# A change to a kernel

A Trainium2 kernel in raw Bass. Each change is traced through the code before it is run; then its result is given, and at the end why.

## The inputs

From the reference program:

~~~python
kernel_name = 'mk_adaln_d1_jaxref_r8_d3ca7a'
~~~

The reference program's inputs, by name, type and shape:

~~~text
L0_attn_x: float32 [4, 512, 128]
L0_attn_Wq: float32 [128, 128]
L0_attn_bq: float32 [128]
L0_attn_Wk: float32 [128, 128]
L0_attn_bk: float32 [128]
L0_attn_Wv: float32 [128, 128]
L0_attn_bv: float32 [128]
L0_ffn_gate_w: float32 [128, 8]
L0_ffn_gate_b: float32 [8]
L0_ffn_w1: float32 [8, 128, 256]
L0_ffn_b1: float32 [8, 256]
L0_ffn_w2: float32 [8, 128, 256]
L0_ffn_b2: float32 [8, 256]
L0_ffn_wg: float32 [8, 256, 256]
L0_ffn_bg: float32 [8, 256]
L0_ffn_w3: float32 [8, 256, 128]
L0_ffn_b3: float32 [8, 128]
L0_c: float32 [4, 128]
L0_wmod: float32 [128, 768]
~~~

## The kernel

This version passes the check below. Parts that the changes do not touch are left out, as marked.

~~~python
from contextlib import ExitStack
import concourse.bass as bass
from concourse import mybir
ALU = mybir.AluOpType
ACT = mybir.ActivationFunctionType
AX_X = mybir.AxisListType.X
F32 = mybir.dt.float32
F32R = mybir.dt.float32r
BF16 = mybir.dt.bfloat16
I32 = mybir.dt.int32
U32 = mybir.dt.uint32
P = 128
NEG = -1e30
EPS = 1e-5
def adaln_block(nc, x_in, wq_in, bq_in, wk_in, bk_in, wv_in, bv_in, gate_w_in, gate_b_in,
                w1_in, b1_in, w2_in, b2_in, wg_in, bg_in, w3_in, b3_in, c_in, wmod_in, out):
    B, T, D = x_in.shape
    E, _, F = w1_in.shape
    assert D == P and T % P == 0 and E == 8 and F == 2 * P
    J = T // P
    NB = B * J
    FC = F // P
    K2 = 2
    NR = NB * K2
    NT = (B * T * K2) // P + E - 1
    EARLY = (2 * T * K2 - E * (P - 1) + P - 1) // P
    LATER = NT - EARLY
    XR, YR, HELD = 12, 6, 8
    NBIAS = 3 * F + D
    SCALE = 1.0 / float(D) ** 0.5
    SCORE_AT = [0, 512, 1024, 896]
    SCORES = 1280
    assert J == 4 and T == 512
    gate_rows = nc.dram_tensor("gate_rows", (B, 2, D), F32).ap()
    CAP = B * T + P
    RW = D + 2
    AT_P, AT_TO = D, D + 1
    xs_rows = nc.dram_tensor("xs_rows", (E * CAP + P, RW), F32).ap()
    y_rows = nc.dram_tensor("y_rows", (NR * P, D), F32).ap()
    x_v = x_in.rearrange("b (j p) d -> p b j d", p=P)
    out_v = out.rearrange("b (j p) d -> p b j d", p=P)
    y_v = y_rows.rearrange("(n p) d -> p n d", p=P)
    col = lambda v: v.rearrange("(p a) -> p a", a=1)
    row = lambda v: v.rearrange("(a n) -> a n", a=1)
    with ExitStack() as ctx:
        def sb(name, shape, dt=F32):
            return ctx.enter_context(nc.sbuf_tensor(name, shape, dt))
        def sem(name):
            return ctx.enter_context(nc.semaphore(name))
        psum = ctx.enter_context(nc.psum_tensor("psum", [P, 8, 512], F32))
        scores_ps = psum[:, 4:7, :].rearrange("p a n -> p (a n)")
        tiny = 320
        ident = sb("ident", [P, P])
        ident_bf = sb("ident_bf", [P, P], BF16)
        causal = sb("causal", [P, P], BF16)
        before = sb("before", [P, P], BF16)
        ones_bf = sb("ones_bf", [P, P], BF16)
        ones = sb("ones", [P, P])
# ... lines 59 to 66 stand in the diff
        c_t = sb("c_t", [P, B])
        wmod = sb("wmod", [P, 6 * D])
        wqk = sb("wqk", [P, 2, P])
        wqk_hi = sb("wqk_hi", [P, 2, P], F32R)
        wqk_lo = sb("wqk_lo", [P, 2, P], F32R)
        wv = sb("wv", [P, P])
        bqk = sb("bqk", [P, 2])
        bv_bc = sb("bv_bc", [P, P])
        gate_w = sb("gate_w", [P, E])
# ... lines 76 to 79 left out
        BIAS_AT = W3_AT + FC * D
        REC = BIAS_AT + NBIAS
        rec = sb("rec", [P, E, REC], F32R)
# ... lines 83 to 86 left out
        gb = sb("gb", [P, B, P])
# ... lines 88 to 96 left out
        norms = sb("norms", [P, 2, 2, J, P])
        xn, xn2 = norms[:, 0], norms[:, 1]
        ht = sb("ht", [P, T])
        ht_hi = sb("ht_hi", [P, T], F32R)
        ht_lo = sb("ht_lo", [P, T], F32R)
        qk_hi = sb("qk_hi", [P, 2, T], F32R)
        qk_lo = sb("qk_lo", [P, 2, T], F32R)
# ... lines 104 to 110 left out
        att = sb("att", [P, J, P])
        rows = sb("rows", [P, 2, J, K2, RW])
        h2t = sb("h2t", [P, T])
        logits = sb("logits", [P, NB, E])
        topv = sb("topv", [P, NB, E])
        topi = sb("topi", [P, NB, E], U32)
        topf = sb("topf", [P, NB, K2])
        gap = sb("gap", [P, NB])
        gap_e = sb("gap_e", [P, NB])
        den = sb("den", [P, NB])
        chosen = sb("chosen", [P, NB, K2, E])
        member = sb("member", [P, B + 1, J + 2, E], BF16)
# ... lines 123 to 145 stand in the diff
        xt = sb("xt", [P, 2, 2 * P], F32R)
        x12 = h2t
        z = ht[:, 0:F]
        zt_hi = ht_hi[:, :].rearrange("p (n f) -> p n f", n=2)
        zt_lo = ht_lo[:, :].rearrange("p (n f) -> p n f", n=2)
        s = ht[:, F:2 * F]
        st = sb("st", [P, 2, F])
        y1 = sb("y1", [P, P])
        y = sb("y", [P, YR, P])
# ... lines 155 to 217 left out
        gap_e_ready = sem("gap_e_ready")
        prob_ready = sem("prob_ready")
        pos_ready = sem("pos_ready")
        pad_ready = sem("pad_ready")
        ranks_taken = sem("ranks_taken")
        row_to_ready = sem("row_to_ready")
        total_ready_i = sem("total_ready_i")
        te_ready = sem("te_ready")
        routed = [sem(f"routed{b}") for b in range(B)]
# ... lines 227 to 232 stand in the diff
        m_xt_ps = sem("m_xt_ps")
        m_xt = sem("m_xt")
        m_xt_lo = sem("m_xt_lo")
        m_up_ps = sem("m_up_ps")
        m_x12 = sem("m_x12")
        m_z = sem("m_z")
        m_zt_ps = sem("m_zt_ps")
        m_zt_hi = sem("m_zt_hi")
        m_zt_lo = sem("m_zt_lo")
        m_g_ps = sem("m_g_ps")
        m_bg = sem("m_bg")
        m_s = sem("m_s")
        m_st_ps = sem("m_st_ps")
        m_st = sem("m_st")
        m_y_ps = sem("m_y_ps")
        m_y1 = sem("m_y1")
        m_y = sem("m_y")
        y_loaded = [sem(f"y_loaded{b}") for b in range(B)]
# ... lines 251 to 263 stand in the diff
            es = slice(n % NCH * CH, n % NCH * CH + CH)
            full = raw[:, :].rearrange("p (e n) -> p e n", e=E)[:, es]
# ... lines 266 to 271 stand in the diff
            sp.dma_start(c_sb[:], c_in).then_inc(c_loaded, 16)
            sp.dma_start(x[:, 0], x_v[:, 0]).then_inc(x_loaded[0], 16)
            sp.dma_start(wmod[:], wmod_in).then_inc(wmod_loaded, 16)
            for b in range(1, B):
                sp.dma_start(x[:, b], x_v[:, b]).then_inc(x_loaded[b], 16)
            for n, w in enumerate((wq_in, wk_in)):
                sp.dma_start(wqk[:, n], w).then_inc(wqkv_loaded, 16)
            sp.dma_start(wv[:], wv_in).then_inc(wqkv_loaded, 16)
            with nc.allow_non_contiguous_dma("one value to each partition"):
                for n, w in enumerate((bq_in, bk_in)):
                    sp.dma_start(bqk[:, n:n + 1], col(w)).then_inc(small_loaded, 16)
            sp.dma_start(bv_bc[:], row(bv_in).to_broadcast([P, D])).then_inc(small_loaded, 16)
            sp.dma_start(gate_w[:], gate_w_in).then_inc(small_loaded, 16)
            sp.dma_start(gate_b[:], row(gate_b_in).to_broadcast([P, E])).then_inc(small_loaded, 16)
            sp.wait_ge(gates_ready, 1)
            sp.dma_start(gate_rows, gates[:]).then_inc(gates_stored, 16)
            raw12 = raw[:, :].rearrange("p (e t f) -> p e t f", e=E, t=2)
            for n in range(NCH):
                es = slice(n * CH, n * CH + CH)
                for t, w in enumerate((w1_in, w2_in)):
                    sp.dma_start(raw12[:, es, t], w[es].rearrange("e h f -> h e f")).then_inc(w_loaded[n], 16)
            sp.wait_ge(gates_stored, 16)
            for n, g in enumerate((ga, gb)):
                sp.dma_start(g[:], gate_rows[:, n].unsqueeze(0).to_broadcast([P, B, D])).then_inc(gates_loaded, 16)
            at = BIAS_AT
            for b_in in (b1_in, b2_in, bg_in, b3_in):
                n = b_in.shape[1]
                sp.dma_start(rec[:, :, at:at + n].bitcast(F32), b_in.unsqueeze(0).to_broadcast([P, E, n])) \
                    .then_inc(bias_loaded, 16)
                at += n
            w3_v = w3_in.rearrange("e (c p) d -> p c e d", c=FC)
            for n in range(FC):
                sp.dma_start(w3[:, :, n * D:n * D + D], w3_v[:, n]).then_inc(w3_loaded, 16)
            rawg = raw[:, :].rearrange("p (a g) -> p a g", g=F)
            wg_v = wg_in.rearrange("e (c p) g -> p (e c) g", c=FC)
            for n in range(NCH):
                half = slice(n * CH * FC, (n + 1) * CH * FC)
                sp.wait_ge(w_lo_ready, n + 1)
# ... lines 310 to 315 stand in the diff
            for t in range(NT):
                if t == EARLY:
                    sp.wait_ge(total_ready_i, 1)
                    for e in range(E):
                        end = sp.value_load(total_i[0:1, e:e + 1], min_val=0, max_val=E * CAP)
                        sp.dma_start(xs_rows[bass.ds(end, P)], pad[:]).then_inc(padded, 16)
                    sp.wait_ge(te_ready, 2)
                    sp.wait_ge(spare_stored, 16)
# ... lines 324 to 344 stand in the diff
            def done(ins):
                steps[0] += 1
                ins.then_inc(const_step, 1)
                pool.wait_ge(const_step, steps[0])
            nc.gpsimd.memset(eps_col[:], EPS)
            nc.gpsimd.memset(ones[:], 1.0)
            done(nc.gpsimd.memset(ident[:], 0.0))
            done(nc.gpsimd.affine_select(out=ident[:], in_=ident[:], compare_op=ALU.not_equal, fill=1.0, base=0,
                                         pattern=[[-1, P]], channel_multiplier=1))
            nc.gpsimd.memset(ones_bf[:], 1.0)
            done(nc.gpsimd.memset(causal[:], 0.0))
            done(nc.gpsimd.tensor_copy(ident_bf[:], ident[:]))
            nc.gpsimd.affine_select(out=causal[:], in_=causal[:], compare_op=ALU.is_ge, fill=NEG, base=0,
                                    pattern=[[1, P]], channel_multiplier=-1)
            nc.gpsimd.affine_select(out=before[:], in_=ones_bf[:], compare_op=ALU.is_gt, fill=0.0, base=0,
                                    pattern=[[1, P]], channel_multiplier=-1).then_inc(consts_ready, 1)
# ... lines 361 to 369 stand in the diff
            def weights_lo(n):
                pool.wait_ge(w_hi_ready, n + 1)
                full, hi, lo = weights(n)
                for e in range(CH):
                    for c in range(2):
                        half = slice(c * F, c * F + F)
                        ins = nc.gpsimd.tensor_tensor(lo[:, e, half], full[:, e, half], hi[:, e, half].bitcast(F32),
                                                      ALU.subtract)
                ins.then_inc(w_lo_ready, 1)
            counts = [0]
            def refine1(first, last, ready):
                rows = slice(first * J, last * J)
# ... lines 382 to 389 left out
                then(nc.gpsimd.tensor_scalar(even, mv1[:, :, 1], EPS, None, ALU.add))
                then(nc.gpsimd.tensor_tensor(odd, even, guess, ALU.mult))
                then(nc.gpsimd.tensor_tensor(even, odd, guess, ALU.mult))
                then(nc.gpsimd.tensor_scalar(odd, even, -0.5, 1.5, ALU.mult, ALU.add))
                then(nc.gpsimd.tensor_tensor(rstd[:, 0, rows], odd, guess, ALU.mult))
                then(nc.gpsimd.tensor_tensor(even, mv1[:, :, 0], rstd[:, 0, rows], ALU.mult))
                then(nc.gpsimd.tensor_scalar(nmr[:, 0, rows], even, -1.0, None, ALU.mult))
            def normalise1(b):
                if b >= 2:
                    pool.wait_ge(xt_ps_ready, b - 1)
                for j in range(J):
                    n = b * J + j
                    ins = nc.gpsimd.tensor_scalar(xn[:, b % 2, j], x[:, b, j], rstd[:, 0, n:n + 1], nmr[:, 0, n:n + 1],
                                             ALU.mult, ALU.add)
# ... lines 404 to 409 left out
            def row_to(b):
                if b >= 2:
                    pool.wait_ge(routed[b - 2], 16 * J * K2)
                at = rows[:, b % 2].rearrange("p j k w -> p (j k) w")[:, :, AT_TO].bitcast(I32)
                nc.gpsimd.iota(at, pattern=[[P, J * K2]], base=b * J * K2 * P, channel_multiplier=1) \
                    .then_inc(row_to_ready, 1)
            def send(b):
                pool.wait_ge(pos_ready, b + 1)
# ... lines 418 to 420 left out
                for j in range(J):
                    for k in range(K2):
                        n = (b * J + j) * K2 + k
# ... lines 424 to 435 left out
            for t in range(NT):
                pool.wait_ge(m_y, t + 1)
                nc.gpsimd.indirect_dma_start(
                    y_rows, bass.IndirectOffsetOnAxis(xg[:, t % XR, AT_TO:AT_TO + 1].bitcast(U32), axis=0),
                    y[:, t % YR], None, bounds_check=NR * P - 1, oob_is_err=False).then_inc(scattered[t % YR], 16)
        class Expert:
# ... lines 442 to 445 left out
            def load(self, t):
                if 0 <= t < NT:
                    if t == 0:
                        self.engine.wait_ge(first_ready, 2)
                    if t == EARLY:
                        self.engine.wait_ge(te_ready, 2)
                    reg = self.regs[t % HELD]
                    at = te_a[0:1, t:t + 1] if t < EARLY else te[0:1, t - EARLY:t - EARLY + 1]
                    self.engine.reg_load(reg, at)
                    self.held[t] = self.engine.snap(reg, min_val=0, max_val=(E - 1) * REC)
            def cut(self, t, at, size):
                return rec_all[:, bass.ds(self.held[t] + at, size)]
        has = lambda t: 0 <= t < NT
        @block.scalar
        def _(act):
# ... lines 461 to 496 left out
            def guess2(b):
                act.wait_ge(var2_ready, b + 1)
                rsqrt_guess(1, slice(b * J, b * J + J), rs2_ready)
# ... lines 500 to 508 left out
            def h2t_take(b):
                act.wait_ge(x2t_ps_ready, b + 1)
                ac(h2t[:], psum[:, turned2_in(b)], ACT.Identity, bias=mod_t[:, 2, b:b + 1], scale=mod_t[:, 3, b:b + 1]) \
                    .then_inc(h2t_ready, 1)
            def h2_take(b):
                act.wait_ge(h2_ps_ready, b + 1)
                if b >= 2:
                    act.wait_ge(routed[b - 2], 16 * J * K2)
                ac(rows[:, b % 2, :, :, 0:D],
                   psum[:, 0].rearrange("p (j d) -> p j d", j=J).unsqueeze(2).to_broadcast([P, J, K2, D]),
                   ACT.Copy).then_inc(h2_ready, 1)
            def gap_exp(b):
                act.wait_ge(gap_ready, b + 1)
                blocks = slice(b * J, b * J + J)
                ac(gap_e[:, blocks], gap[:, blocks], ACT.Exp).then_inc(gap_e_ready, 1)
            def guess1(first, last, ready):
                act.wait_ge(var1_ready, ready)
                rsqrt_guess(0, slice(first * J, last * J), rs1_ready)
# ... lines 527 to 566 left out
            for i in range(NT + 5):
# ... lines 568 to 571 left out
                if has(i - 5):
                    t = i - 5
                    act.wait_ge(m_y1, t + 1)
                    if t >= YR:
                        act.wait_ge(scattered[t % YR], 16 * (t // YR))
                    ac(y[:, t % YR], y1[:], ACT.Copy, scale=xg[:, t % XR, AT_P:AT_P + 1]).then_inc(m_y, 1)
                expert.load(i)
                if has(i - 1):
                    act.wait_ge(m_zt_ps, i)
                    ac(zt_hi[:, (i - 1) % 2], psum[:, ZT, 0:F], ACT.Copy).then_inc(m_zt_hi, 1)
                if has(i + 2):
                    xt_round(i + 2)
                if has(i - 3):
                    act.wait_ge(m_st_ps, i - 2)
                    ac(st[:, (i - 3) % 2], psum[:, ST, 0:F], ACT.Copy).then_inc(m_st, 1)
# ... lines 587 to 592 stand in the diff
            steps = [0]
            def done(ins):
                steps[0] += 1
                ins.then_inc(dve_step, 1)
                dve.wait_ge(dve_step, steps[0])
            def over_j(t, b):
                return t[:, b].unsqueeze(1).to_broadcast([P, J, P])
            def variances(layer, blocks, done_sem):
                for n in blocks:
# ... lines 602 to 606 left out
            def refine_begin(layer, b, rs_ready):
                rows = slice(b * J, b * J + J)
                guess, even, odd = rs0[:, layer, rows], newton_a[:, layer, rows], newton_b[:, layer, rows]
                dve.wait_ge(rs_ready, b + 1)
                done(vec.scalar_tensor_tensor(out=even, in0=mv[:, layer, rows, 1], scalar=EPS, in1=guess,
                                              op0=ALU.add, op1=ALU.mult))
                done(vec.scalar_tensor_tensor(out=odd, in0=even, scalar=-0.5, in1=guess, op0=ALU.mult, op1=ALU.mult))
            def refine_end(layer, b):
                rows = slice(b * J, b * J + J)
                guess, odd = rs0[:, layer, rows], newton_b[:, layer, rows]
                done(vec.scalar_tensor_tensor(out=rstd[:, layer, rows], in0=odd, scalar=1.5, in1=guess,
                                              op0=ALU.add, op1=ALU.mult))
                return vec.scalar_tensor_tensor(out=nmr[:, layer, rows], in0=mv[:, layer, rows, 0], scalar=-1.0,
                                                in1=rstd[:, layer, rows], op0=ALU.mult, op1=ALU.mult)
            def ht_rest(b):
                dve.wait_ge(ht_ready, b + 1)
                vec.tensor_tensor(ht_lo[:], ht[:], ht_hi[:].bitcast(F32), ALU.subtract).then_inc(ht_lo_ready, 1)
            def qk_rest(b):
                for n in range(2):
                    dve.wait_ge(qk_hi_ready, 2 * b + n + 1)
                    vec.scalar_tensor_tensor(out=qk_lo[:, n], in0=psum[:, 1 + n], scalar=bqk[:, n:n + 1],
                                             in1=qk_hi[:, n].bitcast(F32), op0=ALU.add, op1=ALU.subtract) \
                        .then_inc(qk_lo_ready, 1)
            def v_take(b):
# ... lines 631 to 633 left out
                vec.tensor_tensor(v[:, b % 2], psum[:, 3].rearrange("p (j d) -> p j d", j=J),
                                  bv_bc[:].unsqueeze(1).to_broadcast([P, J, P]), ALU.add).then_inc(v_ready, 1)
            def logits_take(b):
                dve.wait_ge(logits_ps_ready, b + 1)
                blocks = slice(b * J, b * J + J)
                vec.tensor_tensor(logits[:, blocks], psum[:, 7, 0:J * E].rearrange("p (j e) -> p j e", e=E),
                                  gate_b[:].unsqueeze(1).to_broadcast([P, J, E]), ALU.add).then_inc(logits_ready, 1)
# ... lines 641 to 647 left out
                done(vec.tensor_copy(topf[:, blocks], topi[:, blocks, 0:K2]))
                if b == 0:
                    dve.wait_ge(iota_ready, 1)
                done(vec.tensor_tensor(chosen[:, blocks],
                                       iota_f[:, 0:E].unsqueeze(1).unsqueeze(1).to_broadcast([P, J, K2, E]),
                                       topf[:, blocks].unsqueeze(3).to_broadcast([P, J, K2, E]), ALU.is_equal))
                vec.tensor_tensor(member[:, b, 1:J + 1], chosen[:, blocks, 0], chosen[:, blocks, 1], ALU.add) \
                    .then_inc(member_ready, 1)
                vec.tensor_tensor(gap[:, blocks], topv[:, blocks, 1], topv[:, blocks, 0], ALU.subtract) \
                    .then_inc(gap_ready, 1)
                dve.wait_ge(member_ready, 2 * b + 1)
                with nc.allow_low_precision("counts of at most 136 are whole numbers that bf16 holds"):
                    vec.tensor_reduce(member[:, b + 1, 0], member[:, b, 0:J + 1].rearrange("p n e -> p e n"),
                                      AX_X, ALU.add).then_inc(member_ready, 1)
            def positions(b):
# ... lines 663 to 670 stand in the diff
                done(vec.tensor_tensor(pos_c[:], chosen[:, blocks],
                                       ranks[:, 0:J].unsqueeze(2).to_broadcast([P, J, K2, E]), ALU.mult))
                at = pos_i[:, b * J * K2:(b + 1) * J * K2].rearrange("p (n k) -> p n k", k=K2)
                with nc.allow_low_precision("a row's number is a whole number below 2 ** 24"):
                    vec.tensor_reduce(at, pos_c[:], AX_X, ALU.add).then_inc(pos_ready, 1)
            def probs(b):
                dve.wait_ge(gap_e_ready, b + 1)
                blocks = slice(b * J, b * J + J)
                if b >= 2:
                    dve.wait_ge(routed[b - 2], 16 * J * K2)
                p0, p1 = rows[:, b % 2, :, 0, AT_P], rows[:, b % 2, :, 1, AT_P]
                done(vec.tensor_scalar(den[:, blocks], gap_e[:, blocks], 1.0, None, ALU.add))
                done(vec.reciprocal(p0, den[:, blocks]))
# ... lines 684 to 697 stand in the diff
                vec.scalar_tensor_tensor(out=rb_a[:], in0=te_n, scalar=float(CAP), in1=rb_n,
# ... lines 699 to 706 stand in the diff
            variances(0, range(0, J), var1_ready)
            dve.wait_ge(var1_ready, 1)
            refine_begin(0, 0, rs1_ready)
            done(refine_end(0, 0))
            for j in range(J):
                ins = vec.tensor_scalar(xn[:, 0, j], x[:, 0, j], rstd[:, 0, j:j + 1], nmr[:, 0, j:j + 1],
                                        ALU.mult, ALU.add)
            ins.then_inc(xn_ready, 1)
            dve.wait_ge(mod_ps, 1)
            done(vec.tensor_copy(mod_t[:], psum[:, 3, 0:4 * B].rearrange("p (n b) -> p n b", b=B)))
            for n in (1, 3):
                ins = vec.tensor_scalar(mod_t[:, n], mod_t[:, n], 1.0, None, ALU.add)
# ... lines 719 to 724 left out
            vec.tensor_tensor(wqk_lo[:], wqk[:], wqk_hi[:].bitcast(F32), ALU.subtract).then_inc(wqk_ready, 1)
# ... lines 726 to 728 left out
            done(vec.tensor_scalar(gate_sign[:], g_ps, 0.0, 2.0, ALU.is_ge, ALU.mult))
            done(vec.scalar_tensor_tensor(out=gates[:], in0=gate_sign[:], scalar=-1.0, in1=g_ps,
                                          op0=ALU.add, op1=ALU.mult))
            done(vec.tensor_scalar(gates[:], gates[:], 0.25, None, ALU.max))
            vec.scalar_tensor_tensor(out=gates[:], in0=gate_sign[:], scalar=-1.0, in1=gates[:],
                                     op0=ALU.add, op1=ALU.mult).then_inc(gates_ready, 1)
# ... lines 735 to 740 left out
            for b in range(B + 2):
                if b < B:
                    dve.wait_ge(scores_ready, b + 1)
                    vec.reduce_max(mx[:], scores_ps[:, 0:SCORES], AX_X).then_inc(mx_ready, 1)
# ... lines 745 to 748 left out
                if b < B:
                    dve.wait_ge(mx_t_ready, b + 1)
                    vec.reduce_max(gmx[:], psum[0:1, 6, tiny:tiny + P], AX_X).then_inc(gmx_ready, 1)
                if 1 <= b <= B:
                    refine_end(1, b - 1).then_inc(norm2_ready, 1)
                if b == B:
                    dve.wait_ge(norm2_ready, B)
                    dve.wait_ge(x2t_ps_ready, B - 2)
                    for n in range(NB - J, NB):
                        ins = vec.tensor_scalar(xn2[:, (B - 1) % 2, n % J], x[:, B - 1, n % J], rstd[:, 1, n:n + 1],
                                                nmr[:, 1, n:n + 1], ALU.mult, ALU.add)
                    ins.then_inc(xn2_ready, 1)
                if b < B:
                    dve.wait_ge(gmx_bc_ready, b + 1)
                    vec.tensor_scalar(nbias[:], psum[:, 6, tiny:tiny + 1], -SCALE, None, ALU.mult) \
# ... lines 764 to 779 left out
                if b < B:
# ... lines 781 to 783 left out
                    dve.wait_ge(pv_ready, b + 1)
                    vec.scalar_tensor_tensor(out=att[:], in0=psum[:, 7].rearrange("p (j d) -> p j d", j=J),
                                             scalar=rinv[:, 0:1], in1=over_j(ga, b), op0=ALU.mult, op1=ALU.mult) \
                        .then_inc(att_ready, 1)
                    dve.wait_ge(att_ready, b + 1)
                    vec.tensor_tensor(x[:, b], att[:], x[:, b], ALU.add).then_inc(x1_ready, 1)
                    dve.wait_ge(x1_ready, b + 1)
                    variances(1, range(b * J, b * J + J), var2_ready)
                if b == 2 or b >= B:
# ... lines 793 to 826 stand in the diff
            xt_rest(1)
            expert.load(0)
            for i in range(NT + 4):
                if has(i):
                    b12 = expert.cut(i, BIAS_AT, 2 * F).bitcast(F32)
                    dve.wait_ge(m_up_ps, i + 1)
                    if i >= 1:
                        dve.wait_ge(m_z, i)
                    vec.tensor_tensor(x12[:], psum[:, UP], b12, ALU.add).then_inc(m_x12, 1)
                expert.load(i + 1)
                if has(i):
# ... lines 838 to 840 left out
                    vec.tensor_tensor(z, x12[:, 0:F], x12[:, F:2 * F], ALU.mult).then_inc(m_z, 1)
                if has(i - 1):
                    n = (i - 1) % 2
                    dve.wait_ge(m_zt_hi, i)
                    vec.tensor_tensor(zt_lo[:, n], psum[:, ZT, 0:F], zt_hi[:, n].bitcast(F32), ALU.subtract) \
                        .then_inc(m_zt_lo, 1)
                if has(i + 2):
                    xt_rest(i + 2)
                if has(i - 4):
                    t = i - 4
                    b3 = expert.cut(t, BIAS_AT + 3 * F, D).bitcast(F32)
                    dve.wait_ge(m_y_ps, t + 1)
# ... lines 853 to 868 stand in the diff
            def split_product(acc, w_hi, w_lo, m_hi, m_lo, masked=False):
                mm(acc, w_hi, m_hi, start=True, stop=False)
                if masked:
                    mm(acc[:, 0:P], ident_bf[:], causal[:], start=False, stop=False, skip_group_check=True)
                mm(acc, w_hi, m_lo, start=False, stop=False)
                return mm(acc, w_lo, m_hi, start=False, stop=True)
            pe.wait_ge(silu_c_done, 1)
            pe.wait_ge(consts_ready, 1)
            nc.tensor.transpose(psum[:, 7, 0:B], cs[:], ident[0:B, 0:B]).then_inc(c_t_ps, 1)
            pe.wait_ge(c_t_ready, 1)
            pe.wait_ge(wmod_loaded, 16)
            for n, part in enumerate((0, 1, 3, 4)):
                ins = mm(psum[:, 3, n * B:n * B + B], wmod[:, part * D:part * D + D], c_t[:], start=True, stop=True)
            ins.then_inc(mod_ps, 1)
            def turn_x(b):
                pe.wait_ge(xn_ready, b + 1)
                for j in range(J):
                    ins = nc.tensor.transpose(psum[:, 0, j * P:j * P + P], xn[:, b % 2, j], ident[:])
# ... lines 887 to 903 left out
            def scores(b):
# ... lines 905 to 909 left out
                for i in range(J):
                    n = T - i * P
# ... lines 912 to 914 left out
                    ks, qs = slice(i * P, i * P + P), slice(i * P, T)
# ... lines 916 to 918 left out
            def turn_max(b):
                pe.wait_ge(mx_ready, b + 1)
                nc.tensor.transpose(psum[0:1, 6, tiny:tiny + P], mx[:], ident[:]).then_inc(mx_t_ready, 1)
            def spread_max(b):
                pe.wait_ge(gmx_ready, b + 1)
                mm(psum[:, 6, tiny:tiny + 1], ones[0:1, :], gmx[:], start=True, stop=True).then_inc(gmx_bc_ready, 1)
            def values(b):
                pe.wait_ge(exp_done, b + 1)
                mm(psum[:, 6, tiny:tiny + 1], ones[:], rowsum[:], start=True, stop=True).then_inc(total_ready, 1)
# ... lines 928 to 932 left out
                for j in range(J):
                    if b == B - 1 and j == J - 1:
                        rank(b - 2)
                    for i in range(j + 1):
                        at = SCORE_AT[i] + (j - i) * P
                        ins = mm(psum[:, 7, j * P:j * P + P], ex[:, at:at + P], v[:, b % 2, i],
                                 start=(i == 0), stop=(i == j))
                ins.then_inc(pv_ready, 1)
            def turn_x2(b):
# ... lines 942 to 948 left out
                for j in range(J):
                    ins = nc.tensor.transpose(psum[:, turned2_in(b), j * P:j * P + P], xn2[:, b % 2, j], ident[:])
                ins.then_inc(x2t_ps_ready, 1)
            def gate(b):
# ... lines 953 to 956 left out
                for j in range(J):
                    ins = mm(psum[:, 7, j * E:j * E + E], h2t[:, j * P:j * P + P], gate_w[:], start=True, stop=True)
                ins.then_inc(logits_ps_ready, 1)
            def turn_h2(b):
# ... lines 961 to 964 left out
                for j in range(J):
                    ins = nc.tensor.transpose(psum[:, 0, j * P:j * P + P], h2t[:, j * P:j * P + P], ident[:])
                ins.then_inc(h2_ps_ready, 1)
            def rank(b):
                pe.wait_ge(member_ready, 2 * b + 1)
                pe.wait_ge(v_ready, B)
                if b >= 1:
                    pe.wait_ge(pos_ready, b)
                at = psum[:, 3, 0:(J + 1) * E]
                mm(at, before[:], member[:, b, 1:J + 2].rearrange("p n e -> p (n e)"), start=True, stop=False)
                for n in range(J):
                    mm(at[:, (n + 1) * E:], ones_bf[:],
                       member[:, b, n + 1].unsqueeze(1).to_broadcast([P, J - n, E]), start=False, stop=False,
                       skip_group_check=True)
                mm(at, ones_bf[:], member[:, b, 0].unsqueeze(1).to_broadcast([P, J + 1, E]),
                   start=False, stop=True).then_inc(ranks_ready, 1)
            turn_x(0)
            for n, part in enumerate((2, 5)):
                ins = mm(psum[0:B, 4, n * D:n * D + D], c_t[:], wmod[:, part * D:part * D + D], start=True, stop=True)
# ... lines 984 to 1018 left out
            def turn_rows(t):
                pe.wait_ge(xg_loaded[t % XR], 16 * (t // XR + 1))
                if t >= 1:
                    pe.wait_ge(m_xt_lo, t)
                nc.tensor.transpose(psum[:, XT, 0:P], xg[:, t % XR, 0:D], ident[:]).then_inc(m_xt_ps, 1)
            expert = Expert(pe)
            mm(psum[:, G, 0:F], ones_bf[:], before[:].unsqueeze(1).to_broadcast([P, FC, P]), start=True, stop=True) \
# ... lines 1026 to 1032 left out
            for i in range(NT + 4):
# ... lines 1034 to 1039 left out
                if has(i - 1):
# ... lines 1041 to 1043 left out
                    for c in range(FC):
                        ins = nc.tensor.transpose(psum[:, ZT, c * P:c * P + P], z[:, c * P:c * P + P], ident[:])
# ... lines 1046 to 1049 left out
                if has(i - 3):
                    t = i - 3
                    pe.wait_ge(m_s, t + 1)
                    for c in range(FC):
                        ins = nc.tensor.transpose(psum[:, ST, c * P:c * P + P], s[:, c * P:c * P + P], ident[:])
                    ins.then_inc(m_st_ps, 1)
                if has(i - 2):
# ... lines 1057 to 1060 left out
                    for c in range(FC):
                        hi, lo = (zt[:, t % 2, c * P:c * P + P] for zt in (zt_hi, zt_lo))
                        w_hi, w_lo = (expert.cut(t, at + c * F, F) for at in (WG_HI, WG_LO))
                        mm(acc, hi, w_hi, start=False, stop=False, skip_group_check=True)
                        mm(acc, lo, w_hi, start=False, stop=False, skip_group_check=True)
                        ins = mm(acc, hi, w_lo, start=False, stop=(c == FC - 1), skip_group_check=True)
                    ins.then_inc(m_g_ps, 1)
                if has(i - 4):
                    t = i - 4
                    pe.wait_ge(m_st, t + 1)
                    if t >= 1:
                        pe.wait_ge(m_y1, t)
                    acc = psum[:, Y, 0:P]
                    for c in range(FC):
# ... lines 1075 to 1080 stand in the diff
_OUTS = [((4, 512, 128), 'float32')]
def kernel(**inputs):
    import numpy as _np
    import concourse.bacc as _bacc
    from concourse import mybir as _mybir
    from concourse.bass_utils import run_bass_kernel_spmd as _run
    nc = _bacc.Bacc("TRN2", target_bir_lowering=False, num_devices=1)
    arrays, args = {}, []
    for name in _INS:
# ... lines 1090 to 1099 left out
~~~

## The check

Each version is built for the chip and then run in the instruction-level simulator with its race detector on. The run must end, and the outputs must be finite and agree with the reference within bounds. A version can fail by a data race, a semaphore race, a deadlock, NaN or inf, wrong values, a read of memory that it has not written, or a refusal by the build. The simulator fills memory that was never written with NaN and refuses most reads of bytes that still belong to an earlier tile.

## Change 1, to the kernel above

~~~diff
--- before.py
+++ after.py
@@ -59,8 +59,9 @@
         eps_col = sb("eps_col", [P, 1])
         iota_i = sb("iota_i", [P, P], I32)
         iota_f = sb("iota_f", [P, P])
-        base_i = sb("base_i", [1, E], I32)
-        first_i = sb("first_i", [P, E], I32)
+        base_i = sb("base_i", [P, E], I32)
+        first_i = sb("first_i", [P, 3, E], I32)
+        part_i = sb("part_i", [P, 1], I32)
         pad = sb("pad", [P, RW])
         c_sb = sb("c_sb", [B, P])
         cs = sb("cs", [B, P])
@@ -123,23 +124,32 @@
         pos_c = sb("pos_c", [P, J, K2, E])
         pos_i = sb("pos_i", [P, NR], I32)
         total_i = sb("total_i", [1, E], I32)
-        cnt_i = sb("cnt_i", [1, E], I32)
-        base_f = sb("base_f", [1, E])
-        tiles_i = sb("tiles_i", [1, E], I32)
-        tiles_f = sb("tiles_f", [1, E])
-        tiles_to = sb("tiles_to", [1, E])
-        te_cmp = sb("te_cmp", [1, LATER, E])
-        te_at = sb("te_at", [1, LATER, E])
-        te_f = sb("te_f", [1, LATER])
+        cnt_i = sb("cnt_i", [P, 3, E], I32)
+        tiles_i = sb("tiles_i", [P, 3, E], I32)
+        base_f = sb("base_f", [P, E])
+        tile_base = sb("tile_base", [P, 3, E])
+        part_f = sb("part_f", [P, 1])
+        expert_step = sb("expert_step", [P, 3 * E])
+        full_i = sb("full_i", [P, E], I32)
+        full_f = sb("full_f", [P, E])
+        full_to = sb("full_to", [P, E])
+        room = sb("room", [P, E])
+        te_cmp = sb("te_cmp", [1, EARLY, E])
+        te_at = sb("te_at", [1, EARLY, E])
+        te_f = sb("te_f", [1, EARLY])
+        rb_f = sb("rb_f", [1, EARLY])
+        bound = sb("bound", [P, 4, E])
+        runs = sb("runs", [P, 3 * E])
+        run_to = sb("run_to", [P, 3 * E])
+        run_at = sb("run_at", [P, 3 * E + 1])
+        run_step = sb("run_step", [P, 3 * E])
+        run_sum = sb("run_sum", [P, 1])
+        slot_at = sb("slot_at", [P, 1])
+        slot_i = sb("slot_i", [1, LATER], I32)
+        rb_i = sb("rb_i", [1, LATER], I32)
+        te_i = sb("te_i", [1, LATER], I32)
         te = sb("te", [1, LATER], I32)
-        rb_f = sb("rb_f", [1, LATER])
         rb = sb("rb", [1, LATER], I32)
-        full_i = sb("full_i", [1, E], I32)
-        full_f = sb("full_f", [1, E])
-        full_to = sb("full_to", [1, E])
-        room = sb("room", [1, E])
-        taken = sb("taken", [1, E + 1])
-        step_f = sb("step_f", [1, E])
         te_a = sb("te_a", [1, EARLY], I32)
         rb_a = sb("rb_a", [1, EARLY], I32)
         xg = sb("xg", [P, XR, RW])
@@ -227,6 +237,8 @@
         padded = sem("padded")
         spare_stored = sem("spare_stored")
         first_ready = sem("first_ready")
+        slots_ready = sem("slots_ready")
+        slots_ps = sem("slots_ps")
         g_cleared = sem("g_cleared")
         xg_loaded = [sem(f"xg_loaded{r}") for r in range(XR)]
         scattered = [sem(f"scattered{r}") for r in range(YR)]
@@ -251,13 +263,10 @@
         out_ready = sem("out_ready")
         out_stored = sem("out_stored")
         rec_all = rec[:, :, :].rearrange("p e n -> p (e n)")
-        h2t_v = h2t[:].rearrange("p (j d) -> p j d", j=J)
         w3 = rec[:, :, W3_AT:BIAS_AT].bitcast(F32)
         ysb = raw[:, :].rearrange("p (n d) -> p n d", d=D)
         NCH = 4
         CH = E // NCH
-        def att_of(b):
-            return (att[:], h2t_v)[b % 2]
         def turned2_in(b):
             return (7, 7, 1, 2)[b]
         def weights(n):
@@ -266,6 +275,10 @@
             hi, lo = (W12_HI, W12_LO) if n < NCH else (WG_HI, WG_LO)
             return full, rec[:, es, hi:hi + 2 * F], rec[:, es, lo:lo + 2 * F]
         XT, UP, ZT, G, ST, Y = 4, 1, 2, 5, 6, 0
+        TABLE_AT = (0, 1, 2, 4)
+        LAST_OF = [((b + 1) * T * K2 + E * (P - 1)) // P - 1 for b in range(B)]
+        LAST_OF[0] = LAST_OF[1]
+        mixed = norms[:, :, :, :, :].rearrange("p a b j d -> p (a b) j d")
         block = ctx.enter_context(nc.Block())
         @block.sync
         def _(sp):
@@ -310,6 +323,14 @@
                 sp.dma_start(rawg[:, half], wg_v[:, half]).then_inc(w_loaded[NCH + n], 32)
             sp.wait_ge(pad_ready, 1)
             sp.dma_start(xs_rows[E * CAP:E * CAP + P], pad[:]).then_inc(spare_stored, 16)
+            def load_y(b):
+                for r in range(YR):
+                    sp.wait_ge(scattered[r], 16 * len(range(r, LAST_OF[b] + 1, YR)))
+                parts = 2 if b == B - 1 else 1
+                n = J * K2 // parts
+                for part in range(parts):
+                    at = b * J * K2 + part * n
+                    sp.dma_start(ysb[:, at:at + n], y_v[:, at:at + n]).then_inc(y_loaded[b], 16)
             sp.wait_ge(first_ready, 2)
             for b in range(2):
                 sp.wait_ge(routed[b], 16 * J * K2)
@@ -324,21 +345,22 @@
                     sp.wait_ge(padded, 16 * E)
                     for b in range(2, B):
                         sp.wait_ge(routed[b], 16 * J * K2)
+                if t == LAST_OF[1] + 1 + XR:
+                    for b in range(2):
+                        load_y(b)
                 start = rb_a[0:1, t:t + 1] if t < EARLY else rb[0:1, t - EARLY:t - EARLY + 1]
                 at = sp.value_load(start, min_val=0, max_val=E * CAP)
                 if t >= XR:
                     back = t - XR
                     sp.wait_ge(scattered[back % YR], 16 * (back // YR + 1))
                 sp.dma_start(xg[:, t % XR], xs_rows[bass.ds(at, P)]).then_inc(xg_loaded[t % XR], 16)
-            for r in range(YR):
-                sp.wait_ge(scattered[r], 16 * len(range(r, NT, YR)))
-            for b in range(B):
-                n = J * K2
-                sp.dma_start(ysb[:, b * n:b * n + n], y_v[:, b * n:b * n + n]).then_inc(y_loaded[b], 16)
-            for b in range(B):
-                sp.wait_ge(out_ready, b + 1)
-                sp.dma_start(out_v[:, b], x[:, b]).then_inc(out_stored, 16)
-            sp.wait_ge(out_stored, 16 * B)
+            load_y(2)
+            load_y(B - 1)
+            for n in range(2):
+                sp.wait_ge(out_ready, B + n)
+                half = slice(n * J // 2, (n + 1) * J // 2)
+                sp.dma_start(out_v[:, B - 1, half], x[:, B - 1, half]).then_inc(out_stored, 16)
+            sp.wait_ge(out_stored, 16 * (B + 1))
         @block.gpsimd
         def _(pool):
             steps = [0]
@@ -361,9 +383,16 @@
             nc.gpsimd.iota(iota_i[:], pattern=[[1, P]], base=0, channel_multiplier=0)
             nc.gpsimd.iota(base_i[:], pattern=[[CAP, E]], base=0, channel_multiplier=0)
             nc.gpsimd.memset(member[:, :, J + 1], 0.0)
-            done(nc.gpsimd.iota(first_i[:], pattern=[[CAP // P, E]], base=0, channel_multiplier=0))
+            nc.gpsimd.iota(part_i[:], pattern=[[0, 1]], base=0, channel_multiplier=1)
+            nc.gpsimd.memset(expert_step[:], 1.0)
+            nc.gpsimd.memset(run_at[:, 3 * E:], float(E * CAP // P))
+            done(nc.gpsimd.iota(first_i[:], pattern=[[0, 3], [CAP // P, E]], base=0, channel_multiplier=0))
+            for at, value in ((E - 1, 1.0 - E), (2 * E - 1, 1.0 - E), (3 * E - 1, 0.0)):
+                nc.gpsimd.memset(expert_step[:, at:at + 1], value)
+            nc.gpsimd.tensor_copy(part_f[:], part_i[:])
+            nc.gpsimd.tensor_copy(tile_base[:], first_i[:])
             nc.gpsimd.tensor_copy(base_f[:], base_i[:])
-            nc.gpsimd.tensor_copy(member[:, 0, 0], first_i[:])
+            nc.gpsimd.tensor_copy(member[:, 0, 0], first_i[:, 0])
             nc.gpsimd.tensor_copy(iota_f[:], iota_i[:]).then_inc(iota_ready, 1)
             done(nc.gpsimd.memset(pad[:], 0.0))
             nc.gpsimd.memset(pad[:, AT_TO:AT_TO + 1].bitcast(I32), 1 << 20).then_inc(pad_ready, 1)
@@ -587,6 +616,9 @@
                 if has(i - 2):
                     act.wait_ge(m_g_ps, i - 1)
                     ac(s, psum[:, G, 0:F], ACT.Silu).then_inc(m_s, 1)
+            for b in range(B - 1):
+                act.wait_ge(out_ready, b + 1)
+                nc.scalar.dma_start(out_v[:, b], x[:, b]).then_inc(out_stored, 16)
         @block.vector
         def _(dve):
             vec = nc.vector
@@ -663,8 +695,8 @@
                 dve.wait_ge(ranks_ready, b + 1)
                 blocks = slice(b * J, b * J + J)
                 ranks = psum[:, 3, 0:(J + 1) * E].rearrange("p (n e) -> p n e", e=E)
-                if b == 1:
-                    vec.scalar_tensor_tensor(out=cnt_i[:], in0=ranks[0:1, J], scalar=0.0, in1=base_f[:],
+                if b >= 1:
+                    vec.scalar_tensor_tensor(out=cnt_i[:, b - 1], in0=ranks[:, J], scalar=0.0, in1=base_f[:],
                                              op0=ALU.add, op1=ALU.subtract)
                 if b == B - 1:
                     vec.tensor_copy(total_i[:], ranks[0:1, J]).then_inc(total_ready_i, 1)
@@ -684,14 +716,14 @@
                 vec.tensor_tensor(p1, gap_e[:, blocks], p0, ALU.mult).then_inc(prob_ready, 1)
             def first_tiles():
                 cmp, at, te_n, rb_n = te_cmp[:, 0:EARLY], te_at[:, 0:EARLY], te_f[:, 0:EARLY], rb_f[:, 0:EARLY]
-                done(vec.tensor_scalar(full_i[:], cnt_i[:], 7, None, ALU.arith_shift_right))
+                done(vec.tensor_scalar(full_i[:], cnt_i[:, 0], 7, None, ALU.arith_shift_right))
                 done(vec.tensor_copy(full_f[:], full_i[:]))
-                done(vec.tensor_tensor_scan(full_to[:], ones[0:1, 0:E], full_f[:], 0.0, ALU.mult, ALU.add))
+                done(vec.tensor_tensor_scan(full_to[:], ones[:, 0:E], full_f[:], 0.0, ALU.mult, ALU.add))
                 done(vec.tensor_tensor(cmp, iota_f[0:1, 0:EARLY].unsqueeze(2).to_broadcast([1, EARLY, E]),
-                                       full_to[:].unsqueeze(1).to_broadcast([1, EARLY, E]), ALU.is_ge))
+                                       full_to[0:1].unsqueeze(1).to_broadcast([1, EARLY, E]), ALU.is_ge))
                 vec.tensor_tensor(room[:], full_f[:], full_to[:], ALU.subtract)
                 done(vec.tensor_reduce(te_n, cmp, AX_X, ALU.add))
-                done(vec.tensor_tensor(at, cmp, full_f[:].unsqueeze(1).to_broadcast([1, EARLY, E]), ALU.mult))
+                done(vec.tensor_tensor(at, cmp, full_f[0:1].unsqueeze(1).to_broadcast([1, EARLY, E]), ALU.mult))
                 done(vec.tensor_reduce(rb_n, at, AX_X, ALU.add))
                 done(vec.tensor_tensor(rb_n, iota_f[0:1, 0:EARLY], rb_n, ALU.subtract))
                 done(vec.tensor_scalar(rb_n, rb_n, float(P), None, ALU.mult))
@@ -699,8 +731,7 @@
                                          op0=ALU.mult, op1=ALU.add).then_inc(first_ready, 1)
                 vec.tensor_scalar(te_a[:], te_n, float(REC), None, ALU.mult).then_inc(first_ready, 1)
                 done(vec.tensor_scalar(room[:], room[:], float(EARLY), 0.0, ALU.add, ALU.max))
-                vec.memset(taken[:, E:E + 1], float(B * T // P))
-                done(vec.tensor_tensor(taken[:, 0:E], room[:], full_f[:], ALU.min))
+                vec.tensor_tensor(bound[:, 0], room[:], full_f[:], ALU.min)
             dve.wait_ge(c_t_ps, 1)
             vec.tensor_copy(c_t[:], psum[:, 7, 0:B]).then_inc(c_t_ready, 1)
             dve.wait_ge(x_loaded[0], 16)
@@ -793,34 +824,54 @@
                     positions(b - 2)
                     probs(b - 2)
             def table_of_tiles(part):
+                flat = lambda t: t.rearrange("p k e -> p (k e)")
                 if part == 0:
-                    done(vec.scalar_tensor_tensor(out=cnt_i[:], in0=total_i[:], scalar=float(P - 1), in1=base_i[:],
-                                                  op0=ALU.add, op1=ALU.subtract))
-                    done(vec.tensor_scalar(tiles_i[:], cnt_i[:], 7, None, ALU.arith_shift_right))
-                    done(vec.tensor_tensor(tiles_f[:], tiles_i[:], taken[:, 0:E], ALU.subtract))
-                    done(vec.tensor_tensor_scan(tiles_to[:], ones[0:1, 0:E], tiles_f[:], 0.0, ALU.mult, ALU.add))
+                    done(vec.tensor_scalar(tiles_i[:], cnt_i[:], float(P - 1), None, ALU.add))
+                    done(vec.tensor_scalar(tiles_i[:], tiles_i[:], 7, None, ALU.arith_shift_right))
+                    done(vec.tensor_copy(bound[:, 1:4], tiles_i[:]))
+                    done(vec.tensor_tensor(runs[:], flat(bound[:, 1:4]), flat(bound[:, 0:3]), ALU.subtract))
                 if part == 1:
-                    done(vec.tensor_tensor(te_cmp[:], iota_f[0:1, 0:LATER].unsqueeze(2).to_broadcast([1, LATER, E]),
-                                           tiles_to[:].unsqueeze(1).to_broadcast([1, LATER, E]), ALU.is_ge))
-                    vec.tensor_tensor(step_f[:], taken[:, 1:E + 1], taken[:, 0:E], ALU.subtract)
-                    done(vec.tensor_reduce(te_f[:], te_cmp[:], AX_X, ALU.add))
-                    done(vec.tensor_tensor(step_f[:], step_f[:], tiles_f[:], ALU.subtract))
+                    done(vec.tensor_tensor_scan(run_to[:], ones[:, 0:3 * E], runs[:], 0.0, ALU.mult, ALU.add))
+                    done(vec.tensor_tensor(runs[:], flat(bound[:, 1:4]), flat(tile_base[:]), ALU.add))
+                    done(vec.tensor_tensor(run_at[:, 0:3 * E], runs[:], run_to[:], ALU.subtract))
+                    done(vec.tensor_tensor(run_step[:], run_at[:, 1:], run_at[:, 0:3 * E], ALU.subtract))
                 if part == 2:
-                    done(vec.tensor_tensor(te_at[:], te_cmp[:], step_f[:].unsqueeze(1).to_broadcast([1, LATER, E]),
-                                           ALU.mult))
-                    done(vec.tensor_reduce(rb_f[:], te_at[:], AX_X, ALU.add))
-                    done(vec.scalar_tensor_tensor(out=rb_f[:], in0=rb_f[:], scalar=taken[:, 0:1],
-                                                  in1=iota_f[0:1, 0:LATER], op0=ALU.add, op1=ALU.add))
+                    done(vec.scalar_tensor_tensor(out=run_step[:], in0=run_step[:], scalar=float(E), in1=expert_step[:],
+                                                  op0=ALU.mult, op1=ALU.add))
+                    vec.tensor_scalar(slot_at[:], run_at[:, 0:1], part_f[:, 0:1], float(E), ALU.add, ALU.mult)
+                    done(vec.scalar_tensor_tensor(out=run_step[:], in0=run_to[:], scalar=part_f[:, 0:1],
+                                                  in1=run_step[:], op0=ALU.is_le, op1=ALU.mult))
+                    done(vec.tensor_reduce(run_sum[:], run_step[:], AX_X, ALU.add))
+                    vec.tensor_tensor(slot_at[:], slot_at[:], run_sum[:], ALU.add).then_inc(slots_ready, 1)
                 if part == 3:
-                    done(vec.tensor_scalar(rb_f[:], rb_f[:], float(P), None, ALU.mult))
-                    done(vec.scalar_tensor_tensor(out=rb_f[:], in0=te_f[:], scalar=float(CAP), in1=rb_f[:],
-                                                  op0=ALU.mult, op1=ALU.add))
-                    vec.tensor_scalar(rb[:], rb_f[:], float(E * CAP), None, ALU.min).then_inc(te_ready, 1)
-                    vec.tensor_scalar(te[:], te_f[:], float(E - 1), float(REC), ALU.min, ALU.mult).then_inc(te_ready, 1)
+                    dve.wait_ge(slots_ps, 1)
+                    done(vec.tensor_copy(slot_i[:], psum[0:1, 3, 0:LATER]))
+                    vec.tensor_scalar(rb_i[:], slot_i[:], 3, None, ALU.arith_shift_right)
+                    done(vec.tensor_scalar(te_i[:], slot_i[:], E - 1, None, ALU.bitwise_and))
+                    vec.tensor_scalar(rb[:], rb_i[:], float(E * CAP // P), float(P), ALU.min, ALU.mult) \
+                        .then_inc(te_ready, 1)
+                    vec.tensor_scalar(te[:], te_i[:], float(REC), None, ALU.mult).then_inc(te_ready, 1)
             def xt_rest(t):
                 dve.wait_ge(m_xt, t + 1)
                 vec.tensor_tensor(xt[:, t % 2, P:2 * P], psum[:, XT, 0:P], xt[:, t % 2, 0:P].bitcast(F32),
                                   ALU.subtract).then_inc(m_xt_lo, 1)
+            def mix_step(b, n, first, last):
+                pair = ysb[:, b * J * K2:(b + 1) * J * K2].rearrange("p (j k) d -> p j k d", k=K2)[:, first:last]
+                to, mine = mixed[:, b, first:last], x[:, b, first:last]
+                if n == 0:
+                    dve.wait_ge(y_loaded[b], 16 if last < J or b < B - 1 else 32)
+                    done(vec.tensor_tensor(to, pair[:, :, 0], pair[:, :, 1], ALU.add))
+                elif n == 1:
+                    g = gb[:, b].unsqueeze(1).to_broadcast([P, last - first, P])
+                    done(vec.tensor_tensor(to, to, g, ALU.mult))
+                else:
+                    vec.tensor_tensor(mine, to, mine, ALU.add).then_inc(out_ready, 1)
+            def mix(b, first, last):
+                for n in range(3):
+                    mix_step(b, n, first, last)
+            def rest_of_tail(n):
+                for at in ((0, 1), (2, 3), (4, 5), (6, 7, 8))[n]:
+                    mix_step(at // 3, at % 3, 0, J)
             expert = Expert(dve)
             dve.wait_ge(bias_loaded, 64)
             xt_rest(0)
@@ -853,16 +904,12 @@
                     if t >= 1:
                         dve.wait_ge(m_y, t)
                     vec.tensor_tensor(y1[:], psum[:, Y, 0:P], b3, ALU.add).then_inc(m_y1, 1)
-                if i < 4:
-                    table_of_tiles(i)
-            for b in range(B):
-                dve.wait_ge(y_loaded[b], 16)
-                if b >= 2:
-                    dve.wait_ge(out_ready, b - 1)
-                pair = ysb[:, b * J * K2:(b + 1) * J * K2].rearrange("p (j k) d -> p j k d", k=K2)
-                done(vec.tensor_tensor(att_of(b), pair[:, :, 0], pair[:, :, 1], ALU.add))
-                done(vec.tensor_tensor(att_of(b), att_of(b), over_j(gb, b), ALU.mult))
-                vec.tensor_tensor(x[:, b], att_of(b), x[:, b], ALU.add).then_inc(out_ready, 1)
+                if i in TABLE_AT:
+                    table_of_tiles(TABLE_AT.index(i))
+                if i >= NT:
+                    rest_of_tail(i - NT)
+            mix(B - 1, 0, J // 2)
+            mix(B - 1, J // 2, J)
         @block.tensor
         def _(pe):
             mm = nc.tensor.matmul
@@ -1075,6 +1122,10 @@
                         ins = mm(acc, st[:, t % 2, c * P:c * P + P],
                                  expert.cut(t, W3_AT + c * D, D).bitcast(F32), start=(c == 0), stop=(c == FC - 1))
                     ins.then_inc(m_y_ps, 1)
+                if i == TABLE_AT[2] + 1:
+                    pe.wait_ge(slots_ready, 1)
+                    pe.wait_ge(pos_ready, B)
+                    nc.tensor.transpose(psum[0:1, 3, 0:P], slot_at[:], ident[:]).then_inc(slots_ps, 1)
 _INS = ['L0_attn_x', 'L0_attn_Wq', 'L0_attn_bq', 'L0_attn_Wk', 'L0_attn_bk', 'L0_attn_Wv', 'L0_attn_bv',
         'L0_ffn_gate_w', 'L0_ffn_gate_b', 'L0_ffn_w1', 'L0_ffn_b1', 'L0_ffn_w2', 'L0_ffn_b2', 'L0_ffn_wg',
         'L0_ffn_bg', 'L0_ffn_w3', 'L0_ffn_b3', 'L0_c', 'L0_wmod']
~~~

### Trace

1. The diff, in order.
 - Constants: `base_i` grows to all partitions and `first_i` from [P, E] to [P, 3, E]; `part_i` is new.
 - Tables: `cnt_i`, `tiles_i`, `base_f`, `full_*` and `room` become 128 partitions high. `bound`, `runs`, `run_to`, `run_at`, `run_step`, `slot_at`, `slot_i` are new; `taken`, `step_f`, `tiles_to` go.
 - Semaphores `slots_ready` and `slots_ps` are added; `att_of` is removed; `TABLE_AT`, `LAST_OF` and `mixed` (over `norms`) are added.
 - SP: `load_y(b)`, two of them at one t; the last block is loaded in two parts; stores are split.
 - Pool: new iotas, memsets and copies.
 - ACT: three output DMAs after its loop.
 - DVE: `cnt_i` at each b >= 1, a new `table_of_tiles`, and `mix_step` in the tail.
 - PE: one transpose into bank 3.

2. Sizes. NT = 32 + 7 = 39, EARLY = 1159 // 128 = 9, LATER = 30, CAP = 2176, CAP // P = 17, E * CAP // P = 136. `LAST_OF` is [14, 22, 30, 38], with entry 0 raised to 22. The special load is at t = 22 + 1 + 12 = 35, below 39, so it is issued. New tables cost about 100 to 130 bytes each per partition and `te_cmp`, `te_at` shrink by 672 bytes each, so space is no concern.

3. Are the counts right on every partition? `member[:, 0, 0]` is 17e on each partition, and the `ones_bf` matmuls sum to 2176e plus the members on all 128 rows. `base_f` holds 2176e on all rows, written by Pool before `iota_ready`, for which DVE waits at b = 0. `cnt_i[:, b - 1]` for b = 1, 2, 3 therefore holds running counts, all three rows written before part 0. The write has no `done`, but the following `done(... pos_c ...)` is a later instruction on the strict FIFO DVE queue.

4. Does the run table give the right slots? `bound[:, 0]` sums to 9, since the full tiles number at least (2048 - 1016) / 128, over 8. A run k covers q in [run_to[k-1], run_to[k]). Its block is 17e + bound_end - run_to[k] + q, exactly `run_at[k] + q`. The sum of `run_step` where `run_to <= q` moves from `run_at[0]` to `run_at[k]`. `expert_step` is 1, with -7 at 7 and 15 and 0 at 23, so the expert goes 0..7 three times and then stays 7. Past the end the block is 136 + q, cut by `min` to 136, row 17408, the spare rows. The coded value stays below 8 * 264 = 2112, exact in fp32; shift by 3 and `& 7` undo it. The values hold.

5. Do DVE neighbours wait? Part 1 overwrites `runs` only after the scan's `done`. In part 2 `slot_at` is written, then two `done` follow before its in-place add. In part 3 `rb_i` is followed by a `done`. `bound[:, 0]` is read after three `done` calls. Pool's `memset(expert_step[:], 1.0)` precedes the `done(iota(first_i))` that its partial memsets follow. All closed.

6. PE transpose into bank 3. `slot_at` is [128, 1] and the output [1, 128] fp32, legal. The loop's banks are 4, 1, 2, 5, 6, 0, so bank 3 is otherwise idle. `pe.wait_ge(pos_ready, B)` puts it after DVE's last rank reads; DVE reads it after `slots_ps`. Can it deadlock? PE waits at the end of i = 3 for DVE's end of i = 2, which needs `m_up_ps` 3 and `m_xt` 5. The printed ACT and DVE look-ahead is i + 2; PE's own `turn_rows` call is in left-out lines, and nothing printed puts it later. DVE's part 3 at i = 4 needs PE's i = 3 only. SP needs `te_ready` 2 at t = 9, after nine loads, enough for DVE's i = 4. No cycle is found.

7. Are all rows of blocks 0 and 1 in tiles 0 to 22? At most (2048 + 1016) / 128 = 23 tiles hold them, and run 0 ends with their rounded-up tiles. For block 2 the bound is 31 tiles, last index 30. The `scattered[r]` waits match: for r = 0 and last 22, 4 tiles give 64. Successive scatters on one r are separated by ACT's `scattered` wait before it refills `y`. Later scatters hit other rows of `y_rows`, with pad rows dropped by the bounds check. The early `load_y` thus reads finished rows.

8. Buffers of the tail. `ysb` covers `raw`, 4096 floats, whose weight readers all precede the scatters of tile 22: Pool's lo work comes first on its queue, and the MoE consumed the results. `mixed` reuses `norms`, last transposed by PE long before i = 39. `x12` is no longer disturbed by the tail. Each `mix_step` closes with `done` before the next one reads `to`.

9. Output counts. `rest_of_tail` gives `out_ready` 1, 2, 3 at DVE's i = 40, 41, 42; the two halves give 4 and 5. ACT waits 1 to 3, SP waits 4 and 5. Five stores give 80, the value of `16 * (B + 1)`. This agrees.

10. The split load of block 3. `parts = 2 if b == B - 1 else 1`, and the loop issues two DMAs in a row, each with `.then_inc(y_loaded[b], 16)`. SP waits for nothing between them. DVE waits `16 if last < J or b < B - 1 else 32`: `mix(3, 0, 2)` waits for 16, `mix(3, 2, 4)` for 32. Can 16 be reached without the first DMA having landed? The Trainium skill's page on DMA says each of up to 16 engines adds 1 when its share lands, that completion is not FIFO per issuing engine, and that two DMAs in flight on one semaphore can fill each other's count. With 10 increments from part 0 and 6 from part 1 the wait passes, while six engines of part 0 still owe data.

11. Does some other line order it? Before the halves, DVE waits only on `y_loaded[0..2]`, other semaphores. `load_y(3)` puts its `scattered` waits before both DMAs, not between. `out_ready` 4 comes after the read. Nothing holds back part 1, so the wait for 16 on `y_loaded[3]` can be met by increments of either DMA. It also leaves the read of `ysb[:, 24:28]` unordered with its write, the same fault seen from the data side.

12. `padded` 128, `bias_loaded` 64, `te_ready` 2 and `out_stored` 80 take the full sum. The partial wait on `y_loaded[3]` is the sole intermediate one among DMAs left free together.

13. Weighing: tables, banks, tail order and counts close. The fault is in steps 10 and 11, present on every schedule as an ambiguous wait, though the data may happen to be right. A detector that follows semaphore increments should report the semaphore first; a data race on `ysb` is the second reading. The forecast is a semaphore race.

Verdict before the run: it fails with a semaphore race (chance of passing: 14 in 100).

### Result

The version failed with a semaphore race.

~~~text
SemaphoreRace: DVE (I-3757) waits for semaphore $229 y_loaded3 >= 16, which can be met by SP (I-816) (incremented it to 16) and also by SP (I-817) (incremented it to 32): on hardware the wait may pass after either.
~~~

## Trying a fix

Steps 10 and 11 found this: SP's I-816 and I-817 are the two parts of `load_y(B - 1)`, and DVE's I-3757 is the wait of `mix(B - 1, 0, J // 2)` for 16 on `y_loaded3`. Each part needs its own semaphore; that keeps the split load.

~~~diff
--- before.py
+++ after.py
@@ -260,5 +260,5 @@
         m_y1 = sem("m_y1")
         m_y = sem("m_y")
-        y_loaded = [sem(f"y_loaded{b}") for b in range(B)]
+        y_loaded = [sem(f"y_loaded{b}") for b in range(B + 1)]
         out_ready = sem("out_ready")
         out_stored = sem("out_stored")
@@ -331,5 +331,5 @@
                 for part in range(parts):
                     at = b * J * K2 + part * n
-                    sp.dma_start(ysb[:, at:at + n], y_v[:, at:at + n]).then_inc(y_loaded[b], 16)
+                    sp.dma_start(ysb[:, at:at + n], y_v[:, at:at + n]).then_inc(y_loaded[b + part], 16)
             sp.wait_ge(first_ready, 2)
             for b in range(2):
@@ -860,5 +860,5 @@
                 to, mine = mixed[:, b, first:last], x[:, b, first:last]
                 if n == 0:
-                    dve.wait_ge(y_loaded[b], 16 if last < J or b < B - 1 else 32)
+                    dve.wait_ge(y_loaded[b if last < J or b < B - 1 else B], 16)
                     done(vec.tensor_tensor(to, pair[:, :, 0], pair[:, :, 1], ALU.add))
                 elif n == 1:
~~~

Part 0 of block 3 raises only `y_loaded[3]` and covers `ysb[:, 24:28]`; part 1 raises only `y_loaded[4]` and covers `ysb[:, 28:32]`. Each half of `mix` waits for 16 on its own semaphore, and blocks 0 to 2 keep theirs. One more semaphore is taken; `y_loaded3` is number 229 of 256, with few declared after it. The larger risk is a second fault hidden so far, such as early loads of `y_rows` beside later scatters. Chance of passing: 88 in 100.

The patched version passed the check.

The check passed on the patched version, which was not run on a chip. The patch cures the fault: each part of block 3's load has its own full count, and the program's waits really differ. Both loads stay in flight together and the first half can still start early, so no overlap is given up; the price is one more semaphore. The three hunks work only together, and the printed lines show no other place to mend.

## Why change 1 failed

The rule is in the Trainium skill's DMA page: each engine adds 1 when its own share lands, so where DMAs on one semaphore are left free together, no count below their full sum shows that the data is there. Before the change each block was one DMA on its own semaphore, and DVE waited for its full 16.

A chip would be exposed too: the same page reports stale partitions measured with two DMAs in flight on one semaphore. This kernel on a chip was not run.

The trace in hindsight. The forecast before the first run was right, by the right cause. Step 10 decided it, and step 11 ruled out any other ordering line.

Step 2 is false in "about 100 to 130 bytes each": `bound` takes 128 bytes per partition and `runs` 96, but the new `slot_at`, `run_sum` and `part_f` take 4. Space is still no concern.

Step 6 is too narrow in "DVE's part 3 at i = 4 needs PE's i = 3 only": that holds for `slots_ps`, but DVE reaches part 3 only after its wait for `m_y_ps` 1, which PE gives in its own i = 4. The printed lines of PE's i = 4 do not wait for part 3, so they close no cycle.

Step 7 is false in "run 0 ends with their rounded-up tiles": by step 4's count run 0 is expert 0's alone, and it is the first eight runs, 0 to 7, that end with those tiles. Its bound of 23 tiles stands.

Step 8 is false in "Each `mix_step` closes with `done`": the steps n = 0 and n = 1 do, while n = 2 ends with `.then_inc(out_ready, 1)` and does not write `to`, so its conclusion stands.

Step 6 rests partly on left-out `turn_rows` calls, and step 8 on left-out uses of `raw` and `norms`. The patched version keeps these lines and passes, which supports both in the simulator only. The second reading, a data race on `ysb`, was not reported in either run.

To carry over. When a change splits one DMA load into parts so that a consumer can start early, check that no wait takes an intermediate count of a semaphore on which several of those DMAs are in flight: only the full sum, or one semaphore for each part, shows which bytes have landed.
